# A change to a kernel

A Trainium2 kernel in Tile for eight cores. Each change is traced through the code before it is run; then its result is given, and at the end why.

## The inputs

From the reference program:

~~~python
kernel_name = 'mk_adaln_d1_jaxref_r8_09cd5b'
_drawn_inputs = setup_float32
def setup_float32(seed: int=0):
    np.random.seed(seed)
    _w = jnp.asarray
    def _L0_attn_setup():
        import jax, jax.numpy as jnp
        import numpy as np
        D = 128
        key = jax.random.key(0)
        ks = jax.random.split(key, 7)
        s = 1.0 / np.sqrt(D)
        return {'x': jax.random.normal(ks[0], (4, 256, D), dtype=jnp.float32), 'Wq': jax.random.uniform(ks[1], (D, D), jnp.float32, -s, s), 'bq': jax.random.uniform(ks[2], (D,), jnp.float32, -s, s), 'Wk': jax.random.uniform(ks[3], (D, D), jnp.float32, -s, s), 'bk': jax.random.uniform(ks[4], (D,), jnp.float32, -s, s), 'Wv': jax.random.uniform(ks[5], (D, D), jnp.float32, -s, s), 'bv': jax.random.uniform(ks[6], (D,), jnp.float32, -s, s)}
    _L0_attn_in = _L0_attn_setup()
    def _L0_ffn_setup():
        import jax, jax.numpy as jnp
        import numpy as np
        EMBED_DIM = 128
        HIDDEN_DIM = 512
        NUM_EXPERTS = 8
        TOP_K = 2
        key = jax.random.key(0)
        ks = jax.random.split(key, 4)
        std1 = float(np.sqrt(2.0 / EMBED_DIM))
        std2 = float(np.sqrt(2.0 / HIDDEN_DIM))
        x = jax.random.normal(ks[0], (1, 256, EMBED_DIM), dtype=jnp.float32)
        w_router = jax.random.normal(ks[1], (EMBED_DIM, NUM_EXPERTS), dtype=jnp.float32) * 0.02
        w1 = jax.random.normal(ks[2], (NUM_EXPERTS, EMBED_DIM, HIDDEN_DIM), dtype=jnp.float32) * std1
        b1 = jnp.zeros((NUM_EXPERTS, HIDDEN_DIM), dtype=jnp.float32)
        w2 = jax.random.normal(ks[3], (NUM_EXPERTS, HIDDEN_DIM, EMBED_DIM), dtype=jnp.float32) * std2
        b2 = jnp.zeros((NUM_EXPERTS, EMBED_DIM), dtype=jnp.float32)
        return {'x': x, 'w_router': w_router, 'w1': w1, 'b1': b1, 'w2': w2, 'b2': b2}
    _L0_ffn_in = _L0_ffn_setup()
    _L0_c = _w((lambda *s: np.random.randn(*s).astype(np.float32) * 0.05)(4, 128))
    _L0_wmod = _w((lambda *s: np.random.randn(*s).astype(np.float32) * 0.05)(128, 6 * 128) * 128 ** (-0.5))
    _d = {'L0_attn_x': _L0_attn_in['x'], 'L0_attn_Wq': _L0_attn_in['Wq'], 'L0_attn_bq': _L0_attn_in['bq'], 'L0_attn_Wk': _L0_attn_in['Wk'], 'L0_attn_bk': _L0_attn_in['bk'], 'L0_attn_Wv': _L0_attn_in['Wv'], 'L0_attn_bv': _L0_attn_in['bv'], 'L0_ffn_w_router': _L0_ffn_in['w_router'], 'L0_ffn_w1': _L0_ffn_in['w1'], 'L0_ffn_b1': _L0_ffn_in['b1'], 'L0_ffn_w2': _L0_ffn_in['w2'], 'L0_ffn_b2': _L0_ffn_in['b2'], 'L0_c': _L0_c, 'L0_wmod': _L0_wmod}
    _x0 = _d['L0_attn_x']
    _d['L0_attn_x'] = jax.random.normal(jax.random.fold_in(jax.random.key(0), 1), (4, 1024, 128), dtype=_x0.dtype)
    del _x0
    return _d
def setup_float32(seed=0):
    import zlib
    import numpy as np
    out = dict(_drawn_inputs(seed))
    spreads = {'L0_ffn_b1': (0.0, 0.8), 'L0_ffn_b2': (0.0, 0.8)}
    factors = {'L0_attn_bq': 3.924, 'L0_attn_bk': 8.0, 'L0_attn_bv': 3.66}
    for name, (base, spread) in spreads.items():
        noise = np.random.default_rng([zlib.crc32(name.encode()), seed]).standard_normal(out[name].shape)
        drawn = base * np.exp(spread * noise) if base else spread * noise
        out[name] = jnp.asarray(drawn.astype(out[name].dtype))
    for name, factor in factors.items():
        out[name] = (out[name] * factor).astype(out[name].dtype)
    return out
def setup_inputs():
    return {k: jnp.asarray(v).astype(jnp.bfloat16) for k, v in setup_float32(0).items()}
~~~

## The kernel

This version passes the check below.

~~~python
from contextlib import ExitStack
import concourse.bass as bass
from concourse import mybir
from concourse.libnrt import (
    PhysicalAddress,
    get_dma_mask_from_physical,
    logical_to_physical_core_id,
)
ACT = mybir.ActivationFunctionType
ALU = mybir.AluOpType
AX = mybir.AxisListType
BF16 = mybir.dt.bfloat16
F32 = mybir.dt.float32
U32 = mybir.dt.uint32
P = 128
D = 128
E = 8
H = 512
NC = 8
T = 4
ARMS = 256
PAIRS = ((0, 2), (2, 2))
Q = 64
A = 16
PIECES = 3
NT = 2 * T
NEAR = 4
def input_shard_spec():
    batch = ("core_a", "core_b")
    return {
        "L0_attn_x": (batch, None, None),
        "L0_c": (batch, None),
    }
def _send_plan(arm):
    rank = arm.logical % NC
    node = arm.node_id_4
    base = arm.logical - rank
    phys = [logical_to_physical_core_id(base + r, node, trn_type="TRN2") for r in range(NC)]
    masks = [get_dma_mask_from_physical(phys[r], phys[0]) for r in range(NC)]
    return rank, PhysicalAddress.from_phys(phys[0], node_id=node), masks
def kernel(tc, ins, outs):
    nc = tc.nc
    out = outs[0]
    x = ins["L0_attn_x"]
    ET = mybir.EngineType
    with ExitStack() as ctx:
        const = ctx.enter_context(tc.sbuf_pool(name="const", bufs=1))
        work = ctx.enter_context(tc.sbuf_pool(name="work", bufs=2))
        gpool = ctx.enter_context(tc.sbuf_pool(name="gpool", bufs=6))
        psT = ctx.enter_context(tc.psum_pool(name="psT", bufs=2))
        psM = ctx.enter_context(tc.psum_pool(name="psM", bufs=2))
        def big():
            return psS.tile([P, 1024], F32, name="big", tag="big")
        def stt(dtype=F32):
            return psT.tile([P, 512], dtype, name="stt", tag="stt")
        def mid(dtype=F32):
            return psM.tile([P, 512], dtype, name="mid", tag="mid")
        front = ExitStack()
        attn = ExitStack()
        ps1 = front.enter_context(tc.psum_pool(name="ps1", bufs=1))
        ps_t = [ps1.tile([P, 512], BF16, name=f"ps_t{g}", tag=f"t{g}") for g in range(3)]
        ps_x = mid()
        ps_g = ps1.tile([P, 512], F32, name="ps_g")
        whole = [const.tile([P, n, 2 * D], BF16, name=f"every{i}") for i, n in enumerate((NC, 4, 4))]
        for ev in whole:
            nc.vector.memset(ev[:].bitcast(U32), 0)
        every = [ev[:] for ev in whole]
        with tc.manual_schedule():
            junk = const.tile([P, 512], BF16, name="junk")
            nc.gpsimd.memset(junk[:], 0.5)
            ident = const.tile([P, P], BF16, name="ident")
            nc.gpsimd.memset(ident[:], 1.0)
            nc.gpsimd.affine_select(
                out=ident[:], in_=ident[:], compare_op=ALU.is_equal, fill=0.0, base=0,
                pattern=[[-1, P]], channel_multiplier=1,
            )
            epst = const.tile([P, 1], F32, name="epst")
            nc.gpsimd.memset(epst[:], 1e-5)
            one4 = const.tile([P, 4], F32, name="one4")
            nc.gpsimd.memset(one4[:, 0:4:2], 0.0)
            nc.gpsimd.memset(one4[:, 1:4:2], 1.0)
            unfold = const.tile([P, P], BF16, name="unfold")
            nc.gpsimd.tensor_copy(out=unfold[:], in_=ident[:])
            nc.gpsimd.memset(unfold[0:1, :], -1.0)
            nc.gpsimd.memset(unfold[:, 0:1], 0.0)
            ones0 = const.tile([P, P], BF16, name="ones0")
            nc.gpsimd.memset(ones0[:], 0.0)
            nc.gpsimd.memset(ones0[:, 0:1], 1.0)
            e0 = const.tile([1, P], BF16, name="e0")
            nc.gpsimd.memset(e0[:], 0.0)
            nc.gpsimd.memset(e0[:, 0:1], 1.0)
            xn = const.tile([P, NT, D], BF16, name="xn")
            nc.gpsimd.memset(xn[:, :, 0:1], 1.0)
            gqk = const.tile([P, D], BF16, name="gqk")
            nc.gpsimd.memset(gqk[:, 0:1], 0.0)
            eidx = const.tile([P, E], F32, name="eidx")
            nc.gpsimd.iota(eidx[:], pattern=[[1, E]], base=0, channel_multiplier=0,
                           allow_small_or_imprecise_dtypes=True)
            tmask = const.tile([P, T], F32, name="tmask")
            nc.gpsimd.memset(tmask[:], 1.0)
            for base, sign in ((0, 1), (E - 1, -1)):
                nc.gpsimd.affine_select(
                    out=tmask[:], in_=tmask[:], compare_op=ALU.is_ge, fill=0.0, base=base,
                    pattern=[[-E * sign, T]], channel_multiplier=sign,
                )
            mhalf = const.tile([P, 2], F32, name="mhalf")
            nc.gpsimd.memset(mhalf[:], -0.5)
            fix = const.tile([P, 2], F32, name="fix")
            nc.gpsimd.memset(fix[:, 0:1], 1.0)
            nc.gpsimd.memset(fix[:, 1:2], 0.0)
            nc.gpsimd.memset(fix[0:1, 0:1], 0.0)
            nc.gpsimd.memset(fix[0:1, 1:2], 1.0)
            vt = const.tile([P, NT, D + 1], BF16, name="vt")
            nc.gpsimd.memset(vt[:, :, D : D + 1], 1.0)
        cc = ctx.enter_context(
            tc.collective(replica_groups=[list(range(NC))], shared_outs=[ev[:] for ev in whole], sems=4)
        )
        recv = cc.sems
        with tc.manual_schedule():
            nc.scalar.preload_act_table_set("natural_log_exp_and_others")
            xs = const.tile([P, 2, T, D], BF16, name="xs")
            x_v = x.rearrange("b (h p j) d -> (b p) h j d", h=2, p=P, j=T)
            nc.sync.dma_start(out=xs[:, 0], in_=x_v[:, 0])
            nc.scalar.dma_start(out=xs[:, 1], in_=x_v[:, 1])
            ccol = const.tile([P, 1], BF16, name="ccol")
            nc.sync.dma_start(out=ccol[:], in_=ins["L0_c"].rearrange("b d -> d b"))
            wmod = const.tile([P, 6, D], BF16, name="wmod")
            nc.scalar.dma_start(out=wmod[:], in_=ins["L0_wmod"].rearrange("k (s d) -> k s d", s=6))
            wq = const.tile([P, D], BF16, name="wq")
            nc.sync.dma_start(out=wq[:], in_=ins["L0_attn_Wq"][:, :])
            wk = const.tile([P, D], BF16, name="wk")
            nc.scalar.dma_start(out=wk[:], in_=ins["L0_attn_Wk"][:, :])
            wv = const.tile([P, D], BF16, name="wv")
            nc.sync.dma_start(out=wv[:], in_=ins["L0_attn_Wv"][:, :])
            bq = const.tile([P, 1], BF16, name="bq")
            nc.sync.dma_start(out=bq[:], in_=ins["L0_attn_bq"].rearrange("(d o) -> d o", o=1))
            bv = const.tile([1, D], BF16, name="bv")
            nc.sync.dma_start(out=bv[:], in_=ins["L0_attn_bv"].rearrange("(o d) -> o d", o=1))
            half_pe = nc.tensor.partition_id() % 2
            w1 = const.tile([P, E, P, 4], BF16, name="w1")
            w2 = const.tile([P, E, 4, D], BF16, name="w2")
            wr = const.tile([P, E], BF16, name="wr")
            b1 = const.tile([P, E, 4], BF16, name="b1")
            b1r = const.tile([1, 2, H], BF16, name="b1r")
            for g in range(0, E, 2):
                nc.sync.dma_start(
                    out=w1[:, g : g + 2],
                    in_=ins["L0_ffn_w1"][g : g + 2].rearrange("e d (p c) -> d e p c", p=P),
                )
                nc.sync.dma_start(
                    out=w2[:, g : g + 2],
                    in_=ins["L0_ffn_w2"][g : g + 2].rearrange("e (p c) d -> p e c d", p=P),
                )
                if g == 0:
                    nc.sync.dma_start(out=b1r[:], in_=ins["L0_ffn_b1"].rearrange("(o e) h -> o e h", o=1)[:, 0:2])
                    nc.sync.dma_start(out=wr[:], in_=ins["L0_ffn_w_router"][:, :])
                    nc.sync.dma_start(out=b1[:], in_=ins["L0_ffn_b1"].rearrange("e (p c) -> p e c", p=P))
                    rank_sp = nc.sync.partition_id()
                    half = rank_sp % 2
                    xo = const.tile([P, T, D], BF16, name="xo")
                    x_own = x[:, bass.ds(half * (T * P), T * P), :]
                    nc.sync.dma_start(
                        out=xo[:, 0:2], in_=x_own.rearrange("b (p j) d -> (b p) j d", p=P)[:, 0:2]
                    )
                    for j in range(2):
                        for h in range(2):
                            nc.sync.dma_start(
                                out=xo[j * Q : (j + 1) * Q, 2 + h],
                                in_=x_own.rearrange("o (a h b j) d -> (o b) a h j d", a=A, b=4, h=2)[:, :, h, 2 + j],
                            )
            ce = const.tile([P, 1], F32, name="ce")
            nc.scalar.activation(out=ce[:], in_=ccol[:], func=ACT.Exp, scale=-1.0)
            xt = xs[:].rearrange("p h j d -> p (h j) d")
            st = const.tile([P, NT, 6], F32, name="st")
            mv1 = const.tile([P, NT, 2], F32, name="mv1")
            rstd = const.tile([P, NT], F32, name="rstd")
            lnv = const.tile([P, NT], F32, name="lnv")
            scol = const.tile([P, 1], BF16, name="scol")
            def bn(t):
                nc.vector.bn_stats(out=st[:, t], in_=xt[:, t])
            def aggr(t):
                nc.vector.bn_aggr(out=mv1[:, t], in_=st[:, t])
            def inv_std(g):
                s = slice(g * 4, g * 4 + 4)
                nc.scalar.activation(out=lnv[:, s], in_=mv1[:, s, 1], func=ACT.Ln, bias=epst[:])
                nc.scalar.activation(out=rstd[:, s], in_=lnv[:, s], func=ACT.Exp, scale=-0.5)
            nmr3 = const.tile([P, 1], F32, name="nmr3")
            def warm(k, n=512, dst=None):
                dst = ps_x if dst is None else dst
                for _ in range(k):
                    nc.tensor.matmul(dst[:, 0:n], lhsT=junk[:, 0:P], rhs=junk[:, 0:n], start=True, stop=True)
            warm(6)
            ps_w = mid()
            ps_v = stt()
            mqk = const.tile([P, D], BF16, name="mqk")
            uq = const.tile([P, 1], F32, name="uq")
            wvT = const.tile([P, D], BF16, name="wvT")
            ps_m = stt()
            bn(0)
            for t in range(1, 5):
                bn(t)
                aggr(t - 1)
            inv_std(0)
            nc.vector.tensor_scalar(out=ce[:], in0=ce[:], scalar1=1.0, scalar2=None, op0=ALU.add)
            bn(5)
            aggr(4)
            nc.vector.reciprocal(out=ce[:], in_=ce[:])
            bn(6)
            aggr(5)
            nc.vector.tensor_tensor(out=scol[:], in0=ccol[:], in1=ce[:], op=ALU.mult)
            bn(7)
            aggr(6)
            nc.vector.scalar_tensor_tensor(
                out=nmr3[:], in0=mv1[:, 3, 0:1], scalar=-1.0, in1=rstd[:, 3:4], op0=ALU.mult, op1=ALU.mult
            )
            aggr(7)
            nc.tensor.matmul(ps_w[:, 0:128], lhsT=wq[:], rhs=wk[:], start=True, stop=True)
            for i, s in enumerate((0, 1, 3, 4)):
                nc.tensor.matmul(ps_m[:, i : i + 1], lhsT=wmod[:, s], rhs=scol[:], start=True, stop=True)
            for i, s in enumerate((2, 5)):
                nc.tensor.matmul(ps_g[:, i * D : i * D + D], lhsT=scol[:].to_broadcast([P, P]), rhs=wmod[:, s],
                                 start=True, stop=True)
            nc.tensor.matmul(ps_v[:, 0:128], lhsT=wv[:], rhs=ident[:], start=True, stop=True)
            nc.scalar.copy(out=mqk[:], in_=ps_w[:, 0:128])
            inv_std(1)
            warm(1)
            nc.tensor.matmul(ps_w[:, 128:129], lhsT=wk[:], rhs=bq[:], start=True, stop=True)
            nc.scalar.copy(out=uq[:], in_=ps_w[:, 128:129])
            modc = const.tile([P, 4], F32, name="modc")
            gsg = const.tile([P, 2, D], F32, name="gsg")
            gab = const.tile([P, 2, D], F32, name="gab")
            gate = const.tile([P, 2, D], F32, name="gate")
            def gate_op(step, i=0):
                raw = ps_g[:, i * D : i * D + D]
                if step == 0:
                    nc.vector.tensor_scalar(
                        out=gsg[:, i], in0=raw, scalar1=0.0, scalar2=-0.5, op0=ALU.is_ge, op1=ALU.add
                    )
                elif step == 1:
                    nc.vector.scalar_tensor_tensor(
                        out=gab[:, i], in0=raw, scalar=4.0, in1=gsg[:, i], op0=ALU.mult, op1=ALU.mult
                    )
                else:
                    nc.vector.scalar_tensor_tensor(
                        out=gate[:, i], in0=gab[:, i], scalar=0.5, in1=gsg[:, i], op0=ALU.max, op1=ALU.mult
                    )
            uT = const.tile([P, NT, P], BF16, name="uT")
            groups = ((0, 4), (4, 2), (6, 2))
            def xn_tile(t):
                if t == 3:
                    nc.scalar.activation(
                        out=xn[:, t, 1:D], in_=xt[:, t, 1:D], func=ACT.Identity, scale=rstd[:, t : t + 1],
                        bias=nmr3[:],
                    )
                else:
                    eng = nc.gpsimd if t == 7 else nc.vector
                    eng.tensor_scalar(
                        out=xn[:, t, 1:D], in0=xt[:, t, 1:D], scalar1=mv1[:, t, 0:1],
                        scalar2=rstd[:, t : t + 1], op0=ALU.subtract, op1=ALU.mult,
                    )
                g = 0 if t < 4 else (t - 4) // 2 + 1
                i = t - groups[g][0]
                nc.tensor.transpose(ps_t[g][:, i * P : (i + 1) * P], xn[:, t], ident[:])
            def untranspose(g):
                t0, n = groups[g]
                dst = uT[:, t0 : t0 + n]
                src = ps_t[g][:, 0 : n * P].rearrange("p (j t) -> p j t", j=n)
                if g < 2:
                    nc.scalar.copy(out=dst, in_=src)
                else:
                    nc.vector.tensor_copy(out=dst, in_=src)
            lmod = const.tile([P, P], BF16, name="lmod")
            nqk = const.tile([P, D], BF16, name="nqk")
            for t in range(8):
                xn_tile(t)
                if t == 0:
                    nc.vector.tensor_tensor(out=modc[:], in0=ps_m[:, 0:4], in1=one4[:], op=ALU.add)
                if t == 1:
                    nc.vector.tensor_scalar(
                        out=lmod[:, 1:P], in0=unfold[:, 1:P], scalar1=modc[:, 1:2], scalar2=None, op0=ALU.mult
                    )
                    nc.vector.tensor_copy(out=lmod[:, 0:1], in_=modc[:, 0:1])
                    nc.tensor.matmul(ps_m[:, 128:256], lhsT=mqk[:], rhs=lmod[:], start=True, stop=True)
                if t == 3:
                    nc.scalar.activation(
                        out=nqk[:, 0:1], in_=ps_m[:, 128:129], func=ACT.Identity, bias=uq[:]
                    )
                    nc.scalar.copy(out=nqk[:, 1:D], in_=ps_m[:, 129:256])
                    untranspose(0)
                if t == 4:
                    nc.tensor.matmul(ps_m[:, 257:384], lhsT=nqk[:], rhs=lmod[:, 1:P], start=True, stop=True)
                if t == 5:
                    untranspose(1)
                    nc.scalar.copy(out=wvT[:], in_=ps_v[:, 0:128])
                warm(1, 128)
            lmod2 = const.tile([P, P], BF16, name="lmod2")
            nc.gpsimd.tensor_scalar(
                out=lmod2[:, 1:P], in0=unfold[:, 1:P], scalar1=modc[:, 3:4], scalar2=None, op0=ALU.mult
            )
            nc.gpsimd.tensor_copy(out=lmod2[:, 0:1], in_=modc[:, 2:3])
            wrm = const.tile([P, 2, E], F32, name="wrm")
            wrs = const.tile([P, 2, 2, E], BF16, name="wrs")
            wrp = const.tile([P, 2, E], BF16, name="wrp")
            b1z = const.tile([P, E - 2, H], BF16, name="b1z")
            for i in (0, 4, 5):
                nc.gpsimd.memset(b1z[:, i].bitcast(U32), 0)
            nc.sync.dma_start(out=b1z[0:1], in_=ins["L0_ffn_b1"].rearrange("(o e) h -> o e h", o=1)[:, 2:8])
            b2 = const.tile([P, D], BF16, name="b2")
            nc.gpsimd.memset(b2[:].bitcast(U32), 0)
            nc.sync.dma_start(
                out=b2[0 : T * E],
                in_=ins["L0_ffn_b2"].rearrange("(o e) d -> o e d", o=1).to_broadcast([T, E, D]),
            )
            wtb = const.tile([P, P], BF16, name="wtb")
            nc.gpsimd.memset(wtb[:].bitcast(U32), 0)
            gate_op(0)
            nc.vector.tensor_copy(out=gqk[:, 1:D], in_=ps_m[:, 257:384])
            untranspose(2)
            uTf = uT[:].rearrange("p t q -> p (t q)")
            ps_q0, ps_q1 = mid(), mid()
            nc.tensor.matmul(ps_q0[:, 0:P], lhsT=gqk[:], rhs=uTf[:, bass.ds(half_pe * (T * P), P)],
                             start=True, stop=True)
            nc.tensor.matmul(ps_q1[:, 0:P], lhsT=gqk[:], rhs=uTf[:, bass.ds(half_pe * (T * P) + P, P)],
                             start=True, stop=True)
            for h in range(2):
                nc.tensor.matmul(
                    ps_q1[:, (1 + h) * P : (2 + h) * P], lhsT=gqk[:],
                    rhs=uTf[:, bass.ds(half_pe * (T * P) + 2 * P, 2 * P)].rearrange(
                        "p (j a h b) -> p h j b a", j=2, a=A, b=4
                    )[:, h],
                    start=True, stop=True,
                )
            nc.tensor.matmul(ps_v[:, 128:256], lhsT=lmod[:], rhs=wvT[:], start=True, stop=False)
            nc.tensor.matmul(ps_v[:, 128:256], lhsT=e0[:], rhs=bv[:], start=False, stop=True)
            qT = const.tile([P, T * P], BF16, name="qT")
            nc.vector.tensor_copy(out=qT[:, 0:P], in_=ps_q0[:, 0:P])
            gate_op(1)
            gate_op(2)
            nc.scalar.copy(out=qT[:, P:512], in_=ps_q1[:, 0 : 3 * P])
            nc.scalar.copy(out=gate[:, 1], in_=ps_g[:, D : 2 * D])
            x1 = const.tile([P, T, D], F32, name="x1")
            h2T = const.tile([P, T, P], BF16, name="h2T")
            u2T = const.tile([P, T, P], BF16, name="u2T")
            w1p = const.tile([P, 5, P, 4], BF16, name="w1p")
            pss, pTs, pso = {}, {}, {}
            s2 = const.tile([P, T, 9], F32, name="s2")
            nc.gpsimd.memset(s2[:, :, 6:8], 0.0)
            mv = const.tile([P, T, 2], F32, name="mv")
            xd = const.tile([P, T, D], F32, name="xd")
            dn = const.tile([P, T], F32, name="dn")
            r2 = const.tile([P, T], F32, name="r2")
            rs = const.tile([P, T], F32, name="rs")
            nmx = const.tile([P, T], BF16, name="nmx")
            def scores(t):
                ps_s = pss[t] = big()
                for g in range(2):
                    nc.tensor.matmul(
                        ps_s[:, g * 512 : (g + 1) * 512], lhsT=qT[:, t * P : (t + 1) * P],
                        rhs=uTf[:, g * 512 : (g + 1) * 512], start=True, stop=True,
                    )
                nc.vector.tensor_reduce(
                    out=nmx[:, t : t + 1], in_=ps_s[:], axis=AX.X, op=ALU.max, negate=True
                )
            def max_row(t):
                row = mid() if t < 2 else pss[t]
                nc.tensor.matmul(row[:, 0:P], lhsT=nmx[:, t : t + 1].to_broadcast([P, P]), rhs=ident[:],
                                 start=True, stop=True)
                nc.scalar.copy(out=qT[0:1, t * P : (t + 1) * P], in_=row[0:1, 0:P])
            pst = {}
            def scores_t(t, gs=(0, 1)):
                if t >= 2 and 0 in gs:
                    wide = big()
                    for g in range(2):
                        pst[t, g] = wide[:, g * 512 : (g + 1) * 512]
                for g in gs:
                    if t < 2:
                        pst[t, g] = stt()[:]
                    for k in range(4):
                        nc.tensor.matmul(pst[t, g][:, k * P : (k + 1) * P], lhsT=uT[:, g * 4 + k],
                                         rhs=qT[:, t * P : (t + 1) * P], start=True, stop=True)
            def exps(t, g):
                if g == 0:
                    pTs[t] = work.tile([P, NT, P], BF16, name="pT", tag="pT")
                nc.scalar.activation(
                    out=pTs[t][:, g * 4 : g * 4 + 4].rearrange("p t q -> p (t q)"), in_=pst[t, g], func=ACT.Exp
                )
            def attend(t, kts=range(NT)):
                if kts[0] == 0:
                    pso[t] = mid()
                ps_o = pso[t]
                for kt in kts:
                    nc.tensor.matmul(
                        ps_o[:, 0 : D + 1], lhsT=pTs[t][:, kt], rhs=vt[:, kt], start=(kt == 0), stop=(kt == NT - 1)
                    )
            def ln2(t, steps):
                c = slice(t, t + 1)
                for step in steps:
                    if step == "x":
                        nc.vector.scalar_tensor_tensor(
                            out=xd[:, t], in0=xo[:, t], scalar=pso[t][:, D : D + 1], in1=pso[t][:, 0:D],
                            op0=ALU.mult, op1=ALU.add,
                        )
                    elif step == "d":
                        nc.vector.tensor_copy(out=dn[:, c], in_=pso[t][:, D : D + 1])
                    elif step == "e":
                        nc.vector.scalar_tensor_tensor(
                            out=s2[:, t, 8:9], in0=dn[:, c], scalar=1e-5 * D, in1=dn[:, c], op0=ALU.mult, op1=ALU.mult
                        )
                    elif step == "s":
                        nc.vector.bn_stats(out=s2[:, t, 0:6], in_=xd[:, t])
                    elif step == "a":
                        nc.vector.bn_aggr(out=mv[:, t], in_=s2[:, t])
                        nc.gpsimd.tensor_tensor(out=r2[:, c], in0=mv[:, t, 1:2], in1=mhalf[:, 0:1], op=ALU.pow)
                    else:
                        xn2 = work.tile([P, D], BF16, name="xn2", tag="xn2")
                        nc.vector.tensor_scalar(
                            out=xn2[:], in0=xd[:, t], scalar1=mv[:, t, 0:1], scalar2=r2[:, c],
                            op0=ALU.subtract, op1=ALU.mult,
                        )
                        bank = stt()
                        ps_h[t] = bank[:, 0 : P // 2].bitcast(BF16)
                        ps_l[0] = bank[:, P : P + T * E]
                        nc.tensor.transpose(ps_h[t], xn2[:], ident[:])
            ps_h, ps_l = {}, [None]
            def ln2_out(t):
                nc.vector.tensor_scalar(
                    out=u2T[:, t], in0=ps_h[t],
                    scalar1=fix[:, 0:1], scalar2=fix[:, 1:2], op0=ALU.mult, op1=ALU.add,
                )
            def ln2_mod(t):
                nc.vector.tensor_scalar(
                    out=h2T[:, t], in0=ps_h[t],
                    scalar1=modc[:, 3:4], scalar2=modc[:, 2:3], op0=ALU.mult, op1=ALU.add,
                )
            FOLDED = (0, 1, 2, 6, 7)
            ps_f = {}
            w1pf = w1p[:].rearrange("p e h c -> p e (h c)")
            def fold_up(e, bank):
                ps_f[e] = bank[:, 0:512]
                biased = e == 2
                nc.tensor.matmul(ps_f[e], lhsT=lmod2[:], rhs=w1[:, e].rearrange("p h c -> p (h c)"),
                                 start=True, stop=not biased)
                if biased:
                    nc.tensor.matmul(ps_f[e], lhsT=ident[:], rhs=b1z[:, 0], start=False, stop=True)
            def fold_out(e):
                if e < 3:
                    nc.scalar.copy(out=w1pf[:, e], in_=ps_f[e])
                else:
                    nc.vector.tensor_tensor(out=w1pf[:, e - 3], in0=ps_f[e], in1=b1z[:, e - 2], op=ALU.add)
            def bias_up(e):
                nc.gpsimd.tensor_tensor(out=w1pf[0:1, e], in0=w1pf[0:1, e], in1=b1r[:, e], op=ALU.add)
            front.close()
            psS = attn.enter_context(tc.psum_pool(name="psS", bufs=2, reuse_waits="tile"))
            gbb = const.tile([P, D], BF16, name="gbb")
            b2g = const.tile([P, T, D], BF16, name="b2g")
            w2g = const.tile([P, E, 4, D], BF16, name="w2g")
            def gate_w2(e, cs=range(4)):
                for c in cs:
                    nc.gpsimd.tensor_tensor(out=w2g[:, e, c], in0=w2[:, e, c], in1=gbb[:], op=ALU.mult)
            wvg = const.tile([P, D], BF16, name="wvg")
            nc.vector.tensor_tensor(out=wvg[:], in0=ps_v[:, 128:256], in1=gate[:, 0], op=ALU.mult)
            scores(0)
            fold_up(0, mid())
            fold_out(0)
            scores(1)
            ps_vv = [stt() for _ in range(2)]
            for t in range(NT):
                nc.tensor.matmul(ps_vv[t // 4][:, (t % 4) * P : (t % 4 + 1) * P], lhsT=uT[:, t], rhs=wvg[:],
                                 start=True, stop=True)
            for g in range(2):
                if g == 1:
                    max_row(0)
                nc.scalar.copy(
                    out=vt[:, g * 4 : g * 4 + 4, 0:D], in_=ps_vv[g][:].rearrange("p (t d) -> p t d", t=4)
                )
            for i in range(2):
                nc.gpsimd.tensor_scalar(
                    out=wrm[:, i], in0=wr[:], scalar1=modc[:, 3 - i : 4 - i], scalar2=None, op0=ALU.mult
                )
            nc.gpsimd.tensor_copy(out=wrs[:, 0], in_=wrm[:])
            nc.gpsimd.tensor_tensor(out=wrs[:, 1], in0=wrm[:], in1=wrs[:, 0], op=ALU.subtract)
            nc.gpsimd.tensor_scalar(
                out=gsg[:, 1], in0=gate[:, 1], scalar1=0.0, scalar2=-0.5, op0=ALU.is_ge, op1=ALU.add
            )
            nc.gpsimd.tensor_tensor(out=gab[:, 1], in0=gate[:, 1], in1=gsg[:, 1], op=ALU.mult)
            nc.gpsimd.tensor_scalar(
                out=gab[:, 1], in0=gab[:, 1], scalar1=4.0, scalar2=0.5, op0=ALU.mult, op1=ALU.max
            )
            nc.gpsimd.tensor_tensor(out=gbb[:], in0=gab[:, 1], in1=gsg[:, 1], op=ALU.mult)
            gate_w2(0)
            bias_up(0)
            scores(2)
            scores_t(0)
            exps(0, 0)
            max_row(1)
            scores(3)
            exps(0, 1)
            scores_t(1, (0,))
            max_row(2)
            exps(1, 0)
            attend(0, range(4))
            scores_t(1, (1,))
            exps(1, 1)
            attend(0, range(4, NT))
            ps_r = pso[0][:, 256 : 256 + E]
            for k in range(4):
                nc.tensor.matmul(ps_r, lhsT=(unfold, ones0)[k // 2][:], rhs=wrs[:, k % 2, k // 2],
                                 start=(k == 0), stop=(k == 3))
            scores_t(2, (0,))
            max_row(3)
            scores_t(2, (1,))
            exps(2, 0)
            exps(2, 1)
            attend(1)
            scores_t(3)
            exps(3, 0)
            exps(3, 1)
            fold_up(1, big())
            fold_out(1)
            nc.scalar.preload_act_table_set("gelu_apprx_tanh_and_others")
            order = (
                "x0 d0 s0 y0 e0 a0 w0 y1 x1 d1 s1 e1 a1 w1 b1 P2 n0 p3 q3 n1 x2 d2 F2 g0 g1 s2 e2 a2 x3 d3"
            ).split()
            for step in order:
                k, t = step[0], int(step[1])
                if k == "y":
                    if t == 0:
                        nc.vector.tensor_copy(out=wrp[:, 0], in_=ps_r)
                    else:
                        nc.vector.tensor_tensor(out=wrp[:, 1], in0=ps_r, in1=wrp[:, 0], op=ALU.subtract)
                    continue
                if k == "b":
                    bias_up(t)
                    continue
                if k == "w":
                    gate_w2(1 + t // 4, (t % 4,))
                    continue
                if k in "Ppq":
                    attend(t, {"P": range(NT), "p": range(4), "q": range(4, NT)}[k])
                elif k == "F":
                    fold_up(t, mid())
                    fold_out(t)
                elif k == "g":
                    ln2_out(t)
                else:
                    ln2(t, k)
            mine = [const.tile([P, 2, D], BF16, name=f"mine{i}") for i in range(2)]
            acc = const.tile([P, T, D], F32, name="acc")
            h2f = h2T[:].rearrange("p t q -> p (t q)")
            gts = {}
            u2f = u2T[:].rearrange("p t q -> p (t q)")
            def gt_of(u):
                if u not in gts:
                    gts[u] = gpool.tile([P, 4, T * P], BF16, name="gt", tag="gt")
                return gts[u]
            def up_part(u, part):
                e, t0, n = u
                gt = gt_of(u)
                w = n * P
                if e in FOLDED:
                    ps = psF.tile([P, 1024], F32, name="up", tag="up")
                    for c in range(4):
                        nc.tensor.matmul(ps[:, c * w : (c + 1) * w], lhsT=w1p[:, FOLDED.index(e), :, c],
                                         rhs=u2f[:, t0 * P : t0 * P + w], start=True, stop=True)
                    nc.scalar.activation(
                        out=gt[:, :, 0:w], in_=ps[:, 0 : 4 * w].rearrange("p (c q) -> p c q", c=4),
                        func=ACT.Gelu_apprx_tanh,
                    )
                    return
                ps = psF.tile([P, 1024], F32, name="up", tag="up")
                for i in range(2):
                    c = part * 2 + i
                    nc.tensor.matmul(ps[:, i * 512 : (i + 1) * 512], lhsT=w1[:, e, :, c],
                                     rhs=h2f[:], start=True, stop=True)
                for i in range(2):
                    c = part * 2 + i
                    nc.scalar.activation(
                        out=gt[:, c], in_=ps[:, i * 512 : (i + 1) * 512], func=ACT.Gelu_apprx_tanh,
                        bias=b1[:, e, c : c + 1],
                    )
            ps2 = {}
            def down(u, ts):
                e, t0, n = u
                if u not in ps2:
                    if e < 3 and t0 > 0:
                        ps2[u] = ps2[e, 0, n][2:]
                    else:
                        bank = mid() if e in (0, 3, 5, 6) else stt()
                        ps2[u] = [bank[:, t * P : (t + 1) * P] for t in range(T)]
                order = [(t, c) for t in ts for c in range(4)]
                for t, c in order:
                    nc.tensor.matmul(
                        ps2[u][t], lhsT=gts[u][:, c, t * P : (t + 1) * P],
                        rhs=w2g[:, e, c], start=(c == 0), stop=(c == 3),
                    )
            def combine(u):
                e, t0, n = u
                for t in range(n):
                    tt = t0 + t
                    nc.vector.scalar_tensor_tensor(
                        out=mine[tt // 2][:, tt % 2] if e == E - 1 else acc[:, tt], in0=ps2[u][t],
                        scalar=wt[:, tt, e : e + 1], in1=(x1 if e == 0 else acc)[:, tt],
                        op0=ALU.mult, op1=ALU.add,
                    )
            units = [(e, t0, n) for t0, n in PAIRS for e in (0, 1, 2)]
            units += [(e, 0, T) for e in (3, 4, 5)]
            tail = [(6, 0, 2), (7, 0, 2), (6, 2, 2)]
            units += tail
            attn.close()
            psF = ctx.enter_context(tc.psum_pool(name="psF", bufs=2, reuse_waits="tile"))
            slots = []
            for u in units:
                slots += [(u, 0)] if u[0] in FOLDED else [(u, 0), (u, 1)]
            up_part(*slots[0])
            up_part(*slots[1])
            fold_up(6, mid())
            ln2(3, "s")
            ln2(3, "e")
            ln2(3, "a")
            ln2(2, "n")
            ln2_mod(0)
            ln2_mod(1)
            up_part(*slots[2])
            ln2(3, "n")
            ln2_out(2)
            ln2_mod(2)
            ln2_out(3)
            down(units[0], (0, 1))
            for t in range(T):
                for i in range(2):
                    nc.tensor.matmul(ps_l[0][:, t * E : (t + 1) * E], lhsT=u2T[:, t], rhs=wrp[:, i],
                                     start=(i == 0), stop=(i == 1))
            nc.vector.reciprocal(out=rs[:], in_=dn[:])
            gate_w2(1, (2, 3))
            gate_w2(2)
            for t in range(T):
                nc.gpsimd.tensor_scalar(
                    out=x1[:, t], in0=xd[:, t], scalar1=rs[:, t : t + 1], scalar2=None, op0=ALU.mult
                )
            for e in range(3, 8):
                gate_w2(e)
                if e == 4:
                    nc.gpsimd.tensor_tensor(out=b2[:], in0=b2[:], in1=gbb[:], op=ALU.mult)
                    for t in range(T):
                        nc.gpsimd.tensor_scalar(
                            out=b2g[:, t], in0=b2[:], scalar1=tmask[:, t : t + 1], scalar2=None, op0=ALU.mult
                        )
            lg = const.tile([P, T, E], F32, name="lg")
            top = const.tile([P, T, E], F32, name="top")
            tix = const.tile([P, T, E], U32, name="tix")
            ld = const.tile([P, T, E], F32, name="ld")
            tif = const.tile([P, T, 2], F32, name="tif")
            mk = const.tile([P, 2, T, E], F32, name="mk")
            th = const.tile([P, T, E], F32, name="th")
            den = const.tile([P, T, E], F32, name="den")
            pe = const.tile([P, T, E], F32, name="pe")
            sm = const.tile([P, T], F32, name="sm")
            wt = const.tile([P, T, E], F32, name="wt")
            wT = const.tile([P, P], BF16, name="wT")
            def route_top():
                nc.vector.tensor_copy(out=lg[:], in_=ps_l[0].rearrange("p (t e) -> p t e", t=T))
                ln2_mod(3)
                for t in range(T):
                    nc.vector.max(out=top[:, t], in_=lg[:, t])
                nc.vector.tensor_tensor(
                    out=ld[:], in0=lg[:], in1=top[:, :, 0:1].to_broadcast([P, T, E]), op=ALU.subtract
                )
                for t in range(T):
                    nc.vector.max_index(out=tix[:, t], in_max=top[:, t], in_values=lg[:, t])
            def route_weights():
                nc.scalar.activation(out=th[:], in_=ld[:], func=ACT.Tanh, scale=0.5)
                fold_out(7)
                nc.vector.tensor_copy(out=tif[:], in_=tix[:, :, 0:2])
                nc.vector.tensor_scalar(out=den[:], in0=th[:], scalar1=-1.0, scalar2=1.0, op0=ALU.mult, op1=ALU.add)
                eb = eidx[:].rearrange("p (o e) -> p o e", o=1).to_broadcast([P, T, E])
                def mask(k):
                    nc.vector.tensor_tensor(
                        out=mk[:, k], in0=eb, in1=tif[:, :, k : k + 1].to_broadcast([P, T, E]), op=ALU.is_equal
                    )
                mask(0)
                nc.vector.reciprocal(out=den[:], in_=den[:])
                mask(1)
                nc.vector.scalar_tensor_tensor(
                    out=pe[:], in0=th[:], scalar=1.0, in1=den[:], op0=ALU.add, op1=ALU.mult
                )
                nc.vector.tensor_tensor(out=mk[:, 0], in0=mk[:, 0], in1=mk[:, 1], op=ALU.add)
                nc.vector.tensor_reduce(out=sm[:], in_=pe[:], axis=AX.X, op=ALU.add)
                nc.vector.tensor_tensor(out=pe[:], in0=pe[:], in1=mk[:, 0], op=ALU.mult)
                nc.vector.reciprocal(out=sm[:], in_=sm[:])
                nc.vector.tensor_tensor(
                    out=wt[:], in0=pe[:], in1=sm[:].rearrange("p (t o) -> p t o", o=1).to_broadcast([P, T, E]),
                    op=ALU.mult,
                )
                nc.vector.tensor_copy(out=wtb[:, 0 : T * E], in_=wt[:].rearrange("p t e -> p (t e)"))
                fold_out(6)
            def finish_unit(u):
                e = u[0]
                if e < 3:
                    if u == units[5]:
                        for e in range(3):
                            combine((e,) + PAIRS[0])
                            combine((e,) + PAIRS[1])
                    return
                if e == 3:
                    nc.vector.tensor_copy(out=wT[:], in_=ps_wt[:, 0:P])
                if e == 4:
                    nc.vector.tensor_tensor(
                        out=acc[:], in0=ps_b[0][:].rearrange("p (t d) -> p t d", t=T), in1=acc[:], op=ALU.add
                    )
                combine(u)
            ps_b = []
            def bias_down():
                ps_b.append(stt())
                for t in range(T):
                    nc.tensor.matmul(ps_b[0][:, t * P : (t + 1) * P], lhsT=wT[:], rhs=b2g[:, t],
                                     start=True, stop=True)
            late = None
            for k, (u, part) in enumerate(slots[:12]):
                if k == 1:
                    route_weights()
                if k == 8:
                    ps_wt = mid(BF16)
                    nc.tensor.transpose(ps_wt[:, 0:P], wtb[:], ident[:])
                if k == 0:
                    route_top()
                for j in ((3,), (4,), (5,), (6,), (7,), (8,), ())[k] if k < 7 else (k + 2,):
                    up_part(*slots[j])
                if late:
                    down(late, (2, 3))
                    finish_unit(late)
                    late = None
                if u[0] in FOLDED:
                    if k == 0:
                        fold_up(7, stt())
                    else:
                        down(u, (0, 1)[: u[2]])
                    finish_unit(u)
                elif part == 1:
                    if u[0] == 4:
                        bias_down()
                    down(u, (0, 1))
                    ps2[u[0], 0, 2] = ps2[u]
                    late = u
            u6, u7, u6b = tail
            combine((5, 0, 2))
            up_part(u6b, 0)
            down(u6, (0, 1))
            combine(u6)
            down(u7, (0, 1))
            combine(u7)
            last = [(7, 2, 1), (7, 3, 1)]
            ps_w7 = psF.tile([P, 1024], F32, name="up", tag="up")
            for i, u in enumerate(last):
                gt = gt_of(u)
                for c in range(4):
                    nc.tensor.matmul(ps_w7[:, i * 512 + c * P : i * 512 + (c + 1) * P], lhsT=w1p[:, FOLDED.index(7), :, c],
                                     rhs=u2f[:, u[1] * P : (u[1] + 1) * P], start=True, stop=True)
            for i, u in enumerate(last):
                nc.scalar.activation(
                    out=gts[u][:, :, 0:P], in_=ps_w7[:, i * 512 : (i + 1) * 512].rearrange("p (c q) -> p c q", c=4),
                    func=ACT.Gelu_apprx_tanh,
                )
            for e in (5, 6, 7):
                for t in (2, 3):
                    u = (e, t, 1)
                    src = {5: late, 6: u6b, 7: u}[e]
                    gt = gts[src][:, :, (t - src[1]) * P : (t - src[1] + 1) * P]
                    if (e, t) == (7, 3):
                        bank = psF.tile([P, 1024], F32, name="up", tag="up")
                    else:
                        bank = mid() if (e, t) in ((5, 3), (6, 2)) else stt()
                    ps2[u] = [bank[:, 0:P]]
                    for c in range(4):
                        nc.tensor.matmul(ps2[u][0], lhsT=gt[:, c], rhs=w2g[:, e, c], start=(c == 0), stop=(c == 3))
                    combine(u)
        out_v = out.rearrange("b (h p j) d -> p (b h) (j d)", h=2, p=P)
        left, right = slice(0, 2 * D), slice(2 * D, 4 * D)
        def send(i, rank, pa, mask, sem):
            def to(ap):
                return bass.Dst(ap, rid=pa.rid, pnc=pa.pnc, write_sem=sem.sem)
            if i == 0:
                moves = [(mine[0][:].rearrange("p t d -> p (t d)"), every[0][:, rank])]
            else:
                moves = [
                    (mine[1][j * Q + b * A : j * Q + (b + 1) * A, i - 1],
                     every[i][rank * A : (rank + 1) * A, b, j * D : (j + 1) * D])
                    for j in range(2) for b in range(4)
                ]
            cc.remote_dma_fused([
                bass.RemoteDMATransfer(
                    dma_engine_mask=mask, pieces=[([bass.Src(src)], [to(dst)]) for src, dst in moves],
                )
            ])
        parts = ((0, 1, NEAR, recv[0]), (0, NEAR, NC, recv[3]), (1, 0, NC, recv[1]), (2, 0, NC, recv[2]))
        def await_part(masks, i, lo, hi, sem):
            total = sum(bin(m).count("1") for m in masks[lo:hi])
            cc.wait_inc(sem, total, acquire=[every[i][:, lo:hi] if i == 0 else every[i]])
        for arm in tc.SwitchCoreId([mybir.EngineType.Pool], n=ARMS):
            rank, pa, masks = _send_plan(arm)
            if rank == 0:
                cc.wait_entry_barrier(synchronizes=[ev[:] for ev in whole])
                for part in parts[:2]:
                    await_part(masks, *part)
            else:
                for i in range(PIECES):
                    send(i, rank, pa, masks[rank], recv[3] if i == 0 and rank >= NEAR else recv[i])
        with tc.If(rank_sp == 0):
            nc.sync.dma_start(out=out_v[:, 0, left], in_=mine[0][:].rearrange("p t d -> p (t d)"))
            for _, lo, hi, _ in parts[:2]:
                nc.sync.dma_start(out=out_v[:, lo:hi, left], in_=every[0][:, lo:hi])
        for arm in tc.SwitchCoreId([mybir.EngineType.Pool], n=ARMS):
            rank, pa, masks = _send_plan(arm)
            if rank == 0:
                for i in (1, 2):
                    send(i, 0, pa, masks[0], recv[i])
                for part in parts[2:]:
                    await_part(masks, *part)
        with tc.If(rank_sp == 0):
            for i in (1, 2):
                nc.sync.dma_start(
                    out=out.rearrange("b (r h c j) d -> (b r) h c (j d)", c=4, h=2, j=4)[:, i - 1, :, right],
                    in_=every[i],
                )
~~~

## The check

Each version is built for the chip and then run in the instruction-level simulator with its race detector on. The run must end, and the outputs must be finite and agree with the reference within bounds. A version can fail by a data race, a semaphore race, a deadlock, NaN or inf, wrong values, a read of memory that it has not written, or a refusal by the build. The simulator fills memory that was never written with NaN and refuses most reads of bytes that still belong to an earlier tile. Tile gives a tile its slot at its first write; tiles of one tag take their slots in the order in which the code first writes them, while other ready work may be reordered; a deadlock over slots is found when the kernel is built. The race detector takes semaphore waits and drains, with what follows from them, as order. Queue order serves between TensorE's matmuls and transposes, except in the row-tile case below; on another engine it does not order a compute instruction's write after an earlier compute instruction's read, whatever the distance. It also counts as data races, when nothing orders them, two engines on one PSUM bank and 32-partition quadrant, reads included; two matmuls from different row tiles of one tiling mode into one bank and quadrant; and two Pool instructions in which different Q7 cores both read or both write the same 16 partitions, the cores being counted from each operand's start partition. A wait on an engine's compute instruction covers its earlier compute instructions. Most reads of SBUF or PSUM bytes last written under another tensor's name are refused, padding included.

## Change 1, to the kernel above

~~~diff
--- before.py
+++ after.py
@@ -96,13 +96,6 @@
             eidx = const.tile([P, E], F32, name="eidx")
             nc.gpsimd.iota(eidx[:], pattern=[[1, E]], base=0, channel_multiplier=0,
                            allow_small_or_imprecise_dtypes=True)
-            tmask = const.tile([P, T], F32, name="tmask")
-            nc.gpsimd.memset(tmask[:], 1.0)
-            for base, sign in ((0, 1), (E - 1, -1)):
-                nc.gpsimd.affine_select(
-                    out=tmask[:], in_=tmask[:], compare_op=ALU.is_ge, fill=0.0, base=base,
-                    pattern=[[-E * sign, T]], channel_multiplier=sign,
-                )
             mhalf = const.tile([P, 2], F32, name="mhalf")
             nc.gpsimd.memset(mhalf[:], -0.5)
             fix = const.tile([P, 2], F32, name="fix")
@@ -302,17 +295,11 @@
             wrs = const.tile([P, 2, 2, E], BF16, name="wrs")
             wrp = const.tile([P, 2, E], BF16, name="wrp")
             b1z = const.tile([P, E - 2, H], BF16, name="b1z")
-            for i in (0, 4, 5):
+            for i in (4, 5):
                 nc.gpsimd.memset(b1z[:, i].bitcast(U32), 0)
             nc.sync.dma_start(out=b1z[0:1], in_=ins["L0_ffn_b1"].rearrange("(o e) h -> o e h", o=1)[:, 2:8])
-            b2 = const.tile([P, D], BF16, name="b2")
-            nc.gpsimd.memset(b2[:].bitcast(U32), 0)
-            nc.sync.dma_start(
-                out=b2[0 : T * E],
-                in_=ins["L0_ffn_b2"].rearrange("(o e) d -> o e d", o=1).to_broadcast([T, E, D]),
-            )
-            wtb = const.tile([P, P], BF16, name="wtb")
-            nc.gpsimd.memset(wtb[:].bitcast(U32), 0)
+            b2 = const.tile([E, D], BF16, name="b2")
+            nc.sync.dma_start(out=b2[:], in_=ins["L0_ffn_b2"][:, :])
             gate_op(0)
             nc.vector.tensor_copy(out=gqk[:, 1:D], in_=ps_m[:, 257:384])
             untranspose(2)
@@ -437,11 +424,11 @@
             w1pf = w1p[:].rearrange("p e h c -> p e (h c)")
             def fold_up(e, bank):
                 ps_f[e] = bank[:, 0:512]
-                biased = e == 2
+                biased = e in (1, 2)
                 nc.tensor.matmul(ps_f[e], lhsT=lmod2[:], rhs=w1[:, e].rearrange("p h c -> p (h c)"),
                                  start=True, stop=not biased)
                 if biased:
-                    nc.tensor.matmul(ps_f[e], lhsT=ident[:], rhs=b1z[:, 0], start=False, stop=True)
+                    nc.tensor.matmul(ps_f[e], lhsT=e0[:], rhs=b1r[:, 1] if e == 1 else b1z[0:1, 0], start=False, stop=True)
             def fold_out(e):
                 if e < 3:
                     nc.scalar.copy(out=w1pf[:, e], in_=ps_f[e])
@@ -452,7 +439,6 @@
             front.close()
             psS = attn.enter_context(tc.psum_pool(name="psS", bufs=2, reuse_waits="tile"))
             gbb = const.tile([P, D], BF16, name="gbb")
-            b2g = const.tile([P, T, D], BF16, name="b2g")
             w2g = const.tile([P, E, 4, D], BF16, name="w2g")
             def gate_w2(e, cs=range(4)):
                 for c in cs:
@@ -519,7 +505,7 @@
             fold_out(1)
             nc.scalar.preload_act_table_set("gelu_apprx_tanh_and_others")
             order = (
-                "x0 d0 s0 y0 e0 a0 w0 y1 x1 d1 s1 e1 a1 w1 b1 P2 n0 p3 q3 n1 x2 d2 F2 g0 g1 s2 e2 a2 x3 d3"
+                "x0 d0 s0 y0 e0 a0 w0 y1 x1 d1 s1 e1 a1 w1 w2 w3 w4 P2 n0 p3 q3 n1 x2 d2 F2 g0 g1 s2 e2 a2 x3 d3"
             ).split()
             for step in order:
                 k, t = step[0], int(step[1])
@@ -631,8 +617,7 @@
                     nc.tensor.matmul(ps_l[0][:, t * E : (t + 1) * E], lhsT=u2T[:, t], rhs=wrp[:, i],
                                      start=(i == 0), stop=(i == 1))
             nc.vector.reciprocal(out=rs[:], in_=dn[:])
-            gate_w2(1, (2, 3))
-            gate_w2(2)
+            gate_w2(2, (1, 2, 3))
             for t in range(T):
                 nc.gpsimd.tensor_scalar(
                     out=x1[:, t], in0=xd[:, t], scalar1=rs[:, t : t + 1], scalar2=None, op0=ALU.mult
@@ -640,11 +625,7 @@
             for e in range(3, 8):
                 gate_w2(e)
                 if e == 4:
-                    nc.gpsimd.tensor_tensor(out=b2[:], in0=b2[:], in1=gbb[:], op=ALU.mult)
-                    for t in range(T):
-                        nc.gpsimd.tensor_scalar(
-                            out=b2g[:, t], in0=b2[:], scalar1=tmask[:, t : t + 1], scalar2=None, op0=ALU.mult
-                        )
+                    nc.gpsimd.tensor_tensor(out=b2[:], in0=b2[:], in1=gbb[0:E], op=ALU.mult)
             lg = const.tile([P, T, E], F32, name="lg")
             top = const.tile([P, T, E], F32, name="top")
             tix = const.tile([P, T, E], U32, name="tix")
@@ -656,7 +637,8 @@
             pe = const.tile([P, T, E], F32, name="pe")
             sm = const.tile([P, T], F32, name="sm")
             wt = const.tile([P, T, E], F32, name="wt")
-            wT = const.tile([P, P], BF16, name="wT")
+            wtb = const.tile([P, T, E], BF16, name="wtb")
+            wT = const.tile([E, T * P], BF16, name="wT")
             def route_top():
                 nc.vector.tensor_copy(out=lg[:], in_=ps_l[0].rearrange("p (t e) -> p t e", t=T))
                 ln2_mod(3)
@@ -691,7 +673,7 @@
                     out=wt[:], in0=pe[:], in1=sm[:].rearrange("p (t o) -> p t o", o=1).to_broadcast([P, T, E]),
                     op=ALU.mult,
                 )
-                nc.vector.tensor_copy(out=wtb[:, 0 : T * E], in_=wt[:].rearrange("p t e -> p (t e)"))
+                nc.vector.tensor_copy(out=wtb[:], in_=wt[:])
                 fold_out(6)
             def finish_unit(u):
                 e = u[0]
@@ -702,7 +684,7 @@
                             combine((e,) + PAIRS[1])
                     return
                 if e == 3:
-                    nc.vector.tensor_copy(out=wT[:], in_=ps_wt[:, 0:P])
+                    nc.vector.tensor_copy(out=wT[:], in_=ps_wt[0:E, 0 : T * P])
                 if e == 4:
                     nc.vector.tensor_tensor(
                         out=acc[:], in0=ps_b[0][:].rearrange("p (t d) -> p t d", t=T), in1=acc[:], op=ALU.add
@@ -712,7 +694,7 @@
             def bias_down():
                 ps_b.append(stt())
                 for t in range(T):
-                    nc.tensor.matmul(ps_b[0][:, t * P : (t + 1) * P], lhsT=wT[:], rhs=b2g[:, t],
+                    nc.tensor.matmul(ps_b[0][:, t * P : (t + 1) * P], lhsT=wT[:, t * P : (t + 1) * P], rhs=b2[:],
                                      start=True, stop=True)
             late = None
             for k, (u, part) in enumerate(slots[:12]):
@@ -720,7 +702,8 @@
                     route_weights()
                 if k == 8:
                     ps_wt = mid(BF16)
-                    nc.tensor.transpose(ps_wt[:, 0:P], wtb[:], ident[:])
+                    for t in range(T):
+                        nc.tensor.transpose(ps_wt[0:E, t * P : (t + 1) * P], wtb[:, t], ident[:])
                 if k == 0:
                     route_top()
                 for j in ((3,), (4,), (5,), (6,), (7,), (8,), ())[k] if k < 7 else (k + 2,):
~~~

### Trace

1. Hunks in order.
   - `tmask`, its memset and its two `affine_select`s are removed.
   - `b1z[:, 0]` is no longer zeroed. `b2` becomes `[E, D]` with a plain DMA and no memset. The early zeroed `wtb` `[P, P]` goes.
   - `fold_up`: `biased` covers e = 1 and 2, and the bias matmul is now `lhsT=e0[:]` with a one-row rhs.
   - `b2g` is removed.
   - `order`: `b1` goes; `w2 w3 w4` arrive after `w1`.
   - The later calls become `gate_w2(2, (1, 2, 3))`. The gating of `b2` uses `gbb[0:E]`, and the `b2g` loop goes.
   - `wtb` becomes `[P, T, E]` and `wT` becomes `[E, T * P]`, both declared later.
   - `route_weights` copies all of `wt` into `wtb`.
   - The copy to `wT` reads `ps_wt[0:E, 0:512]`.
   - `bias_down` contracts over 8 partitions.
   - At k = 8 there are four transposes instead of one, in the same `mid(BF16)` tile.

2. Removed names. `tmask` was read only by the `b2g` loop and `b2g` only by `bias_down`; both readers have changed. `b1z[:, 0]` had one reader, `rhs=b1z[:, 0]` in `fold_up`, now `b1z[0:1, 0]`. Row 0 of all six slices comes from `nc.sync.dma_start(out=b1z[0:1], ...[:, 2:8])`. The full-height reads in `fold_out` are `b1z[:, e - 2]` for e = 6 and 7, slices 4 and 5, which are still zeroed before the DMA. Slices 1 to 3 have no reader. No unwritten byte of `b1z` is read.

3. `fold_up(1, big())`. The first matmul has K = 128 with start=True, stop=False. The second has lhsT `e0` `[1, 128]` and rhs `b1r[:, 1]` `[1, 512]`, start=False, stop=True. Both write columns 0:512 of the tile, 2048 bytes, one bank.
   - Values: `e0` is 1 in column 0 only, so row 0 of the output gains the bias and the other rows gain 0. `b1r` holds experts 0 and 1, so index 1 is expert 1. The fold's columns are `p h c -> p (h c)`, and `w1` was loaded with `(p c)`, so the flat order is the hidden index, the order of `b1r`. For e = 2, `b1z[0:1, 0]` holds expert 2, since that DMA begins at 2.
   - Is the bias applied twice for expert 1? `bias_up(1)` came only from the `b1` token, now gone; the remaining call is `bias_up(0)`. Each of experts 0, 1 and 2 gets its bias once.
   - Could K = 128 followed by K = 1 in one bank be two row tiles of one tiling mode? The operands start at partition 0, and the one-row matmul uses the 32-row mode while the first uses the whole array. The conflict named is between different row tiles of one mode, which these are not. TensorE matmuls also start and complete in program order, as the Trainium skill's tensor engine page states.
   - Accumulation: the first matmul clears the bank's bits and sets them on its 512 columns over all quadrants, so the second adds everywhere.

4. The gating schedule. The `w` step calls `gate_w2(1 + t // 4, (t % 4,))`. Tokens w0 to w3 give expert 1 with c = 0, 1, 2, 3; w4 gives `gate_w2(2, (0,))`. Then `gate_w2(2, (1, 2, 3))` finishes expert 2, and the `gate_w2` calls in the loop from 3 to 7 are unchanged. Each (e, c) slice of `w2g` is written once.
   - Can the earlier Pool work block something it depends on? It reads `w2[:, 1]`, `w2[:, 2]` and `gbb`. The DMAs for g = 0 and g = 2 were issued long before on the SP queue and wait for nothing in this section, and `gbb` is produced earlier on Pool. `a2`'s `pow` only queues behind three more multiplies. There is no cycle.

5. `b2`. The DMA fills 8 partitions by 128 columns from an 8 by 128 input, the whole tile. The gating is `in0=b2[:], in1=gbb[0:E]`, `[8, 128]` against `[8, 128]`, all SBUF, legal on Pool. Every operand starts at partition 0, so Q7 core 0 serves the same 16 partitions for each. The in-place multiply follows the DMA through Tile's dependency on `b2`, and the matmul's read follows the multiply in the same way. The DMA wait on the removed memset disappears with the memset, so nothing is left unordered.

6. `wtb`. It is declared before `route_weights` is called at k = 1. `nc.vector.tensor_copy(out=wtb[:], in_=wt[:])` writes all 32 columns on 128 partitions. The four transposes read `wtb[:, t]`, columns 8t to 8t + 7, all covered without a memset. Since k = 1 precedes k = 8 in code, the writer comes first.

7. The transposes. `in_` is `[128, 8]`, the identity `[128, 128]`, the output `[8, 128]`: `in.T @ identity`. Input and output are both bf16. Per trip (t = 2 fills columns 256:384 in the same way):
   - t = 0 fills columns 0:128;
   - t = 1 fills columns 128:256;
   - t = 3 fills columns 384:512.

   The tile has 512 bf16 columns, 1024 bytes, inside one 2 KiB bank. Does a later transpose damage an earlier one by clearing bits? The skill's PSUM page says a 2-byte transpose overwrites, clearing bits but not data, and that pairs must be aligned 4-byte words. Each run has 128 elements, step 1, and starts at a multiple of 256 bytes, so every element lands at its own address.

8. The reader. At k = 8, `late` is unit 3 (slots 6 and 7), so `finish_unit` copies `ps_wt[0:E, 0 : T * P]`, `[8, 512]`, exactly the region written, into `wT` `[8, 512]`. A bf16 PSUM read by VectorE is permitted and the destination is SBUF. Rows 8 to 127 of the bank are not read. Tile puts the copy after all four transposes because they write the same tile. The `mid` tag count is unchanged, so the slot order is as before.

9. `bias_down` runs at k = 9, part 1 of unit 4. lhsT is `wT[:, t*P:(t+1)*P]` `[8, 128]`, rhs `b2` `[8, 128]`, output 128 by 128. `wT[e, t*128 + q]` is `wt[q, t, e]`, so the sum over e of weight times gated bias is formed. Previously the mask picked those eight rows from 32; the same eight products are summed, from the same bf16 roundings. Four start=True groups lie in disjoint columns, each complete in one matmul, so the cleared bits cost nothing. All four use one row tile at partition 0. `acc` reads `ps_b` at k = 10, after them.

10. Space shrinks: `b2g` and `tmask` are gone, 1 KiB plus a small tile. `wT` grows from 256 to 1024 bytes per partition and `wtb` shrinks, so no sum is needed.

11. Weighing. No fault turned up in coverage, values, bank use or order. The riskiest new access is the read of `ps_wt[0:E, 0 : T * P]` after narrow transposes of 8 columns. It is closed by the loop `nc.tensor.transpose(ps_wt[0:E, t * P : (t + 1) * P], wtb[:, t], ident[:])`, which writes every byte read. A builder objection to an eight-column transpose would be the likeliest surprise, and no printed line points to one. The forecast is that the version should pass.

Verdict before the run: it passes the check (chance of passing: 88 in 100).

### Result

The version passed the check.

## Why change 1 passed

A near version read memory that it had not written, or went out of bounds:

~~~text
concourse.bass_interp.WorkerFailure: Worker process crashed during simulation: 1 (exit code 1), 2 (exit code 1), 3 (exit code 1), 4 (exit code 1), 5 (exit code 1), 6 (exit code 1), 7 (exit code 1), 8 (exit code 1)
Worker 1 raised ValueError: b2_317: access pattern [[4096, 4], [1, 1024]] at element offset 0, with 2-byte elements, spans bytes [0, 2048) of each partition, counted from the tensor's first byte there, but the tensor's bytes there are [0, 256). On trn2 a run past the end does not wrap into the next partition: it lands on whatever is allocated after the tensor in the same one. Keep the access inside the tensor, or allocate one tensor that covers the whole range
[cut]
~~~

From that version to this one (the hunks that bear on the fault; 6 others are left out):

~~~diff
--- before.py
+++ after.py
@@ -300,12 +299,6 @@
                 nc.gpsimd.memset(b1z[:, i].bitcast(U32), 0)
             nc.sync.dma_start(out=b1z[0:1], in_=ins["L0_ffn_b1"].rearrange("(o e) h -> o e h", o=1)[:, 2:8])
-            b2 = const.tile([P, D], BF16, name="b2")
-            nc.gpsimd.memset(b2[:].bitcast(U32), 0)
-            nc.sync.dma_start(
-                out=b2[:].rearrange("(t e) d -> t e d", t=T)[:, 0:E],
-                in_=ins["L0_ffn_b2"].rearrange("(o e) d -> o e d", o=1).to_broadcast([T, E, D]),
-            )
-            wtb = const.tile([P, P], BF16, name="wtb")
-            nc.gpsimd.memset(wtb[:].bitcast(U32), 0)
+            b2 = const.tile([E, D], BF16, name="b2")
+            nc.sync.dma_start(out=b2[:], in_=ins["L0_ffn_b2"][:, :])
             gate_op(0)
             nc.vector.tensor_copy(out=gqk[:, 1:D], in_=ps_m[:, 257:384])
@@ -701,6 +695,5 @@
                 ps_b.append(stt())
                 for t in range(T):
-                    nc.tensor.matmul(ps_b[0][:, t * P : (t + 1) * P], lhsT=wT[t * B : t * B + E, :],
-                                     rhs=b2[t * B : t * B + E, :],
+                    nc.tensor.matmul(ps_b[0][:, t * P : (t + 1) * P], lhsT=wT[:, t * P : (t + 1) * P], rhs=b2[:],
                                      start=True, stop=True)
             late = None
~~~

The easiest place to break was the experts' down-projection bias `b2`, where each of four blocks needs eight expert rows in contraction position. The passing version keeps a single block at partition 0: `b2 = const.tile([E, D], ...)` filled by `nc.sync.dma_start(out=b2[:], in_=ins["L0_ffn_b2"][:, :])`, so dim 0 alone names partitions.

The near version wrote `b2[:].rearrange("(t e) d -> t e d", t=T)[:, 0:E]`. Its message shows `[[4096, 4], [1, 1024]]`: dim 0 steps 32 partitions of 128 elements, and the expert dim merges with d into 8 × 128 = 1024 elements. That is 2048 bytes in a 256-byte row. The rule is in the message and in the Trainium skill's SBUF and DMA pages: later dims step inside one partition's row.

The starting kernel avoided this with the plain slice `b2[0 : T * E]`, while a mask selected the rows.

The near version also took `lhsT=wT[t * B : t * B + E, :]` at partitions 0, 32, 64 and 96 (taking `B`, whose definition is not printed, as the 32 rows of the DMA's blocks) into one `stt()` bank. Those are different row tiles in one bank, a second hazard (not run). Here `wT[:, t * P : (t + 1) * P]` and `b2[:]` both start at partition 0. The four transposes write every byte the copy `ps_wt[0:E, 0 : T * P]` reads.

On a chip. No chip run of this version is shown, and a pass in the simulator leaves that open.

The trace in hindsight. The forecast was right. Step 5 decided it, with the DMA filling the whole 8 by 128 tile, together with step 9, where all four matmuls start at partition 0; steps 6 to 8 cover the bytes of `wtb` and `ps_wt`. Step 11 ranked the `ps_wt` read as riskiest, while the near version broke at the `b2` load. Step 3's claim that the one-row matmul "uses the 32-row mode" was a guess, not supported by a printed line; the same pattern, K = 128 then `e0` with K = 1, stands in the starting kernel's `ps_v` pair. The pass settles the doubt about eight-column transposes for the build and simulator only.

To carry over. When a small per-block operand is laid out again across partitions, check that each SBUF access pattern takes its partitions from dim 0 alone, and that matmuls sharing a PSUM bank and quadrant do not start in different row tiles of one tiling mode when nothing orders them.
